# A change to a kernel

A Trainium2 kernel in Tile for eight cores. Each change is traced through the code before it is run; then its result is given, and at the end why.

## The inputs

From the reference program:

~~~python
kernel_name = 'mk_cond_resid_d1_seqx_r4_8c6c49'
_drawn_inputs = setup_float32
def setup_float32(seed: int=0):
    np.random.seed(seed)
    _w = jnp.asarray
    def _rec_inputs():
        import jax
        import jax.numpy as jnp
        _rk = jax.random.key(0)
        x = -0.0002928 + 1 * jax.random.normal(jax.random.fold_in(_rk, 1), (64, 64, 256), jnp.float32)
        _lenS = 64 - jax.random.randint(jax.random.fold_in(_rk, 7), (64,), 0, max(1, 64 // 4) + 1, jnp.int32)
        _lenS2 = 64 - jax.random.randint(jax.random.fold_in(_rk, 8), (64,), 0, max(1, 64 // 4) + 1, jnp.int32)
        cond_256 = -0.106481 + 1.03144 * jax.random.normal(jax.random.fold_in(_rk, 11), (64, 64), jnp.float32)
        return (x, cond_256)
    x, cond_256 = _rec_inputs()
    def _L0_cond_setup():
        import jax, jax.numpy as jnp
        import numpy as np
        TOP_K = 2
        EPS = 1e-06
        B, S, H, G, E, M = (2, 512, 256, 64, 8, 512)
        key = jax.random.key(0)
        ks = jax.random.split(key, 16)
        s_h = 1.0 / np.sqrt(H)
        s_g = 1.0 / np.sqrt(G)
        s_m = 1.0 / np.sqrt(M)
        return {'x': jax.random.normal(ks[0], (B, S, H), jnp.float32), 'genre_embed': jax.random.normal(ks[1], (B, 1, G), jnp.float32), 'rms_w': jnp.ones((H,), jnp.float32), 'wg_W': jax.random.normal(ks[2], (H, E), jnp.float32) * s_h, 'wg_b': jnp.zeros((E,), jnp.float32), 'gg_W': jax.random.normal(ks[3], (G, E), jnp.float32) * s_g, 'gg_b': jnp.zeros((E,), jnp.float32), 'W1': jax.random.normal(ks[4], (E, H, M), jnp.float32) * s_h, 'b1': jnp.zeros((E, M), jnp.float32), 'W2': jax.random.normal(ks[5], (E, M, M), jnp.float32) * s_m, 'b2': jnp.zeros((E, M), jnp.float32), 'W3': jax.random.normal(ks[6], (E, M, H), jnp.float32) * s_m, 'b3': jnp.zeros((E, H), jnp.float32)}
    _L0_cond_all = _L0_cond_setup()
    _L0_cond_in = {k: v for k, v in _L0_cond_all.items() if k in ('rms_w', 'wg_W', 'wg_b', 'gg_W', 'gg_b', 'W1', 'b1', 'W2', 'b2', 'W3', 'b3')}
    del _L0_cond_all
    return {'x': x, 'cond_256': cond_256, 'L0_cond_rms_w': _L0_cond_in['rms_w'], 'L0_cond_wg_W': _L0_cond_in['wg_W'], 'L0_cond_wg_b': _L0_cond_in['wg_b'], 'L0_cond_gg_W': _L0_cond_in['gg_W'], 'L0_cond_gg_b': _L0_cond_in['gg_b'], 'L0_cond_W1': _L0_cond_in['W1'], 'L0_cond_b1': _L0_cond_in['b1'], 'L0_cond_W2': _L0_cond_in['W2'], 'L0_cond_b2': _L0_cond_in['b2'], 'L0_cond_W3': _L0_cond_in['W3'], 'L0_cond_b3': _L0_cond_in['b3']}
def setup_float32(seed=0):
    import zlib
    import numpy as np
    out = dict(_drawn_inputs(seed))
    spreads = {'L0_cond_rms_w': (1.0, 0.2),
     'L0_cond_wg_b': (0.0, 0.1),
     'L0_cond_gg_b': (0.0, 0.1),
     'L0_cond_b1': (0.0, 0.32),
     'L0_cond_b2': (0.0, 0.1),
     'L0_cond_b3': (0.0, 0.1)}
    factors = {}
    for name, (base, spread) in spreads.items():
        noise = np.random.default_rng([zlib.crc32(name.encode()), seed]).standard_normal(out[name].shape)
        drawn = base * np.exp(spread * noise) if base else spread * noise
        out[name] = jnp.asarray(drawn.astype(out[name].dtype))
    for name, factor in factors.items():
        out[name] = (out[name] * factor).astype(out[name].dtype)
    return out
def setup_inputs():
    return {k: jnp.asarray(v).astype(jnp.bfloat16) for k, v in setup_float32(0).items()}
~~~

## The kernel

This version passes the check below.

~~~python
from contextlib import ExitStack
from concourse import mybir
from concourse.masks import make_identity
from concourse.libnrt import (
    PhysicalAddress, get_dma_mask_from_physical, logical_to_physical_core_id)
BF = mybir.dt.bfloat16
F32 = mybir.dt.float32
I32 = mybir.dt.int32
U16 = mybir.dt.uint16
ALU = mybir.AluOpType
AF = mybir.ActivationFunctionType
AX = mybir.AxisListType
E, H, M, G = 8, 256, 512, 64
TT = 4
CAP = 64
GROUPS = [list(range(8))]
NF = 4
NH = E - NF
NU = NF + 2 * NH
ALL, HA, HB = (0, 4), (0, 2), (2, 4)
UNITS = [(e, ALL) for e in range(NF)] + [(e, HA) for e in range(NF, E)] + [(e, HB) for e in range(NF, E)]
def input_shard_spec():
    return {"x": (None, ("core_a", "core_b", "hbm"), None)}
def kernel(tc, ins, outs):
    nc = tc.nc
    out = outs[0]
    x = ins["x"]
    cond = ins["cond_256"]
    rms = ins["L0_cond_rms_w"]
    wgW, wgb = ins["L0_cond_wg_W"], ins["L0_cond_wg_b"]
    ggW, ggb = ins["L0_cond_gg_W"], ins["L0_cond_gg_b"]
    W1, b1 = ins["L0_cond_W1"], ins["L0_cond_b1"]
    W2, b2 = ins["L0_cond_W2"], ins["L0_cond_b2"]
    W3, b3 = ins["L0_cond_W3"], ins["L0_cond_b3"]
    with (
        tc.sbuf_pool(name="const", bufs=1) as cp,
        tc.sbuf_pool(name="work", bufs=2) as wp,
        tc.psum_pool(name="acc", bufs=1) as accp,
        tc.psum_pool(name="mm", bufs=4) as mmp,
        tc.psum_pool(name="tp", bufs=2) as tpp,
        nc.allow_non_contiguous_dma("small parameter loads"),
        ExitStack() as stack,
    ):
        x_sb = cp.tile([128, TT, H], BF, name="x_sb")
        nc.sync.dma_start(out=x_sb[0:64], in_=x[:, 0:TT, :])
        nc.scalar.dma_start(out=x_sb[64:128], in_=x[:, TT:2 * TT, :])
        wrm = cp.tile([128, 2], F32, name="wrm")
        nc.vector.memset(wrm[:], 0.0)
        nc.scalar.activation(wrm[:, 1:2], wrm[:, 0:1], AF.Exp)
        cond_sb = cp.tile([64, G], BF, name="cond_sb")
        nc.scalar.dma_start(out=cond_sb[:], in_=cond[:, :])
        wg_sb = cp.tile([128, 2, E], BF, name="wg_sb")
        nc.sync.dma_start(out=wg_sb[:], in_=wgW.rearrange("(k p) e -> p k e", p=128))
        w1 = [cp.tile([128, 2, M], BF, name=f"w1_{e}") for e in range(E)]
        w2 = [cp.tile([128, 4, M], BF, name=f"w2_{e}") for e in range(E)]
        w3 = [cp.tile([128, 4, H], BF, name=f"w3_{e}") for e in range(E)]
        prm = cp.tile([80, 128], BF, name="prm")
        for e in range(E):
            nc.sync.dma_start(out=w1[e][:], in_=W1[e].rearrange("(k p) m -> p k m", p=128))
            if e == 0:
                nc.sync.dma_start(out=prm[0:32, :], in_=b1.rearrange("e (t p) -> (e t) p", p=128))
                nc.sync.dma_start(out=prm[32:64, :], in_=b2.rearrange("e (t p) -> (e t) p", p=128))
                nc.sync.dma_start(out=prm[64:80, :], in_=b3.rearrange("e (t p) -> (e t) p", p=128))
            nc.sync.dma_start(out=w2[e][:], in_=W2[e].rearrange("(k p) m -> p k m", p=128))
            nc.sync.dma_start(out=w3[e][:], in_=W3[e].rearrange("(k p) m -> p k m", p=128))
        ident = cp.tile([128, 128], BF, name="ident")
        make_identity(nc, ident[:])
        gg_sb = cp.tile([G + 2, E], BF, name="gg_sb")
        rms_sb = cp.tile([128, 2], BF, name="rms_sb")
        nc.gpsimd.dma_start(out=rms_sb[:], in_=rms.rearrange("(k p) -> p k", p=128))
        nc.gpsimd.dma_start(out=gg_sb[0:G, :], in_=ggW[:, :])
        nc.gpsimd.dma_start(out=gg_sb[G:G + 1, :], in_=wgb.rearrange("(o e) -> o e", o=1))
        nc.gpsimd.dma_start(out=gg_sb[G + 1:G + 2, :], in_=ggb.rearrange("(o e) -> o e", o=1))
        mhalf = cp.tile([128, TT], F32, name="mhalf")
        nc.vector.memset(mhalf[:], -0.5)
        tri = cp.tile([128, 128], BF, name="tri")
        nc.gpsimd.memset(tri[:], 1.0)
        nc.gpsimd.affine_select(
            out=tri[:], in_=tri[:], compare_op=ALU.is_gt, fill=0.0, base=0,
            pattern=[[1, 128]], channel_multiplier=-1,
        )
        ones = cp.tile([128, 128], BF, name="ones")
        nc.vector.memset(ones[:], 1.0)
        io_i = cp.tile([128, CAP], I32, name="io_i")
        nc.gpsimd.iota(io_i[:], pattern=[[1, CAP]], base=1, channel_multiplier=0)
        io64 = cp.tile([128, CAP], BF, name="io64")
        nc.vector.tensor_copy(io64[:], io_i[:])
        io8 = cp.tile([128, E], F32, name="io8")
        nc.vector.tensor_scalar(io8[:], io_i[:, 0:E], -1.0, None, op0=ALU.add)
        yT = []
        for i in range(2):
            yT.append([])
            for hh in range(2):
                t = cp.tile([128, TT, 128], BF, name=f"yT{i}{hh}")
                nc.vector.memset(t[:], 0.0)
                yT[i].append(t)
        engs = {"pe": nc.tensor, "act": nc.scalar, "dve": nc.vector}
        creg, nreg = {}, {}
        for nm, eng in engs.items():
            c = {v: eng.alloc_register(f"{nm}_c{v}") for v in (1, 128, CAP, TT, 2)}
            for v, r in c.items():
                eng.reg_mov(r, v)
            creg[nm] = c
            nreg[nm] = [eng.alloc_register(f"{nm}_n{u}") for u in range(NU)]
        ss = cp.tile([128, TT], F32, name="ss")
        junk = cp.tile([128, TT, H], F32, name="junk")
        for t in range(TT):
            if t % 2 == 0:
                nc.scalar.activation(junk[:, t, :], x_sb[:, t, :], AF.Square, accum_out=ss[:, t:t + 1])
            else:
                nc.vector.scalar_tensor_tensor(
                    junk[:, t, :], x_sb[:, t, :], 1.0, x_sb[:, t, :],
                    op0=ALU.mult, op1=ALU.mult, accum_out=ss[:, t:t + 1])
        ms = cp.tile([128, TT], F32, name="ms")
        nc.gpsimd.tensor_scalar(ms[:], ss[:], 1.0 / H, 1e-6, op0=ALU.mult, op1=ALU.add)
        rstd = cp.tile([128, TT], F32, name="rstd")
        nc.gpsimd.tensor_tensor(rstd[:], ms[:], mhalf[:], op=ALU.pow)
        wf = cp.tile([128, 2, E], F32, name="wf")
        nc.vector.tensor_tensor(wf[:], wg_sb[:], rms_sb[:].unsqueeze(2).to_broadcast([128, 2, E]), op=ALU.mult)
        whl = cp.tile([128, 2, 2, E], BF, name="whl")
        nc.vector.tensor_copy(whl[:, :, 0, :], wf[:])
        nc.vector.tensor_tensor(whl[:, :, 1, :], wf[:], whl[:, :, 0, :], op=ALU.subtract)
        xT_ps = tpp.tile([128, TT, 2, 128], BF, name="xT_ps", tag="tp")
        for t in range(TT):
            for k in range(2):
                nc.tensor.transpose(xT_ps[:, t, k, :], x_sb[:, t, k * 128:(k + 1) * 128], ident[:])
        xT = cp.tile([128, TT, 2, 128], BF, name="xT")
        nc.vector.tensor_copy(xT[:, 0:2], xT_ps[:, 0:2])
        nc.scalar.copy(xT[:, 2:4], xT_ps[:, 2:4])
        cT_ps = tpp.tile([64, 64], BF, name="cT_ps", tag="tp")
        nc.tensor.transpose(cT_ps[:], cond_sb[:], ident[0:64, 0:64])
        cT = cp.tile([G + 2, 2, 64], BF, name="cT")
        nc.vector.memset(cT[G:G + 2], 1.0)
        nc.vector.tensor_copy(cT[0:G, 0, :], cT_ps[:])
        nc.scalar.copy(cT[0:G, 1, :], cT_ps[:])
        gl_ps = mmp.tile([128, E], F32, name="gl_ps", tag="mm")
        nc.tensor.matmul(gl_ps[:], lhsT=cT[:].rearrange("g a b -> g (a b)"), rhs=gg_sb[:], start=True, stop=True)
        gl = cp.tile([128, E], F32, name="gl")
        nc.vector.tensor_copy(gl[:], gl_ps[:])
        lg_ps = mmp.tile([128, TT, E], F32, name="lg_ps", tag="mm")
        for t in range(TT):
            i = 0
            for k in range(2):
                for hl in range(2):
                    nc.tensor.matmul(lg_ps[:, t, :], lhsT=xT[:, t, k, :], rhs=whl[:, k, hl, :],
                                     start=(i == 0), stop=(i == 3))
                    i += 1
        lgs = cp.tile([128, TT, E], F32, name="lgs")
        nc.vector.tensor_tensor(lgs[:], lg_ps[:], rstd[:].unsqueeze(2).to_broadcast([128, TT, E]), op=ALU.mult)
        logit = cp.tile([128, TT, E], F32, name="logit")
        nc.vector.tensor_tensor(logit[:], lgs[:], gl[:].unsqueeze(1).to_broadcast([128, TT, E]), op=ALU.add)
        m8 = cp.tile([128, TT, 8], F32, name="m8")
        idx = cp.tile([128, TT, 8], U16, name="idx")
        for t in range(TT):
            nc.vector.max(m8[:, t, :], logit[:, t, :])
        for t in range(TT):
            nc.vector.max_index(idx[:, t, :], m8[:, t, :], logit[:, t, :])
        eq = cp.tile([128, TT, 2, E], BF, name="eq")
        nc.vector.tensor_tensor(
            eq[:], idx[:, :, 0:2].unsqueeze(3).to_broadcast([128, TT, 2, E]),
            io8[:].unsqueeze(1).unsqueeze(1).to_broadcast([128, TT, 2, E]), op=ALU.is_equal)
        mask = cp.tile([128, TT, E], BF, name="mask")
        nc.vector.tensor_tensor(mask[:], eq[:, :, 0, :], eq[:, :, 1, :], op=ALU.add)
        cum_ps = mmp.tile([128, 2, TT * E], F32, name="cum_ps", tag="mm")
        mflat = mask[:].rearrange("p t e -> p (t e)")
        nc.tensor.matmul(cum_ps[:, 0, :], lhsT=tri[:], rhs=mflat, start=True, stop=True)
        nc.tensor.matmul(cum_ps[:, 1, :], lhsT=ones[:], rhs=mflat, start=True, stop=True)
        valm = cp.tile([128, TT, E], BF, name="valm")
        nc.vector.scalar_tensor_tensor(
            valm[:].rearrange("p t e -> p (t e)"), cum_ps[:, 0, :], 1.0, mflat, op0=ALU.add, op1=ALU.mult)
        ncnt = cp.tile([128, NU], F32, name="ncnt")
        cnt_te = cum_ps[:, 1, :].rearrange("p (t e) -> p e t", t=TT)
        nc.vector.tensor_reduce(ncnt[:, 0:NF], cnt_te[:, 0:NF, :], axis=AX.X, op=ALU.max)
        nc.vector.tensor_reduce(ncnt[:, NF:NF + NH], cnt_te[:, NF:E, 0:2], axis=AX.X, op=ALU.max)
        nc.vector.tensor_reduce(ncnt[:, NF + NH:NU], cnt_te[:, NF:E, 2:4], axis=AX.X, op=ALU.max)
        ncl = cp.tile([128, NU], I32, name="ncl")
        nc.vector.tensor_scalar(ncl[:], ncnt[:], float(CAP), 1.0, op0=ALU.min, op1=ALU.max)
        dl = cp.tile([128, TT, E], F32, name="dl")
        nc.gpsimd.tensor_tensor(dl[:], logit[:], m8[:, :, 0:1].to_broadcast([128, TT, E]), op=ALU.subtract)
        ex = cp.tile([128, TT, E], F32, name="ex")
        nc.scalar.activation(ex[:], dl[:], AF.Exp)
        sm = cp.tile([128, TT], F32, name="sm")
        nc.vector.tensor_reduce(sm[:], ex[:], axis=AX.X, op=ALU.add)
        rs = cp.tile([128, TT], F32, name="rs")
        nc.vector.reciprocal(rs[:], sm[:])
        cwu = cp.tile([128, TT, E], F32, name="cwu")
        nc.gpsimd.tensor_tensor(cwu[:], ex[:], mask[:], op=ALU.mult)
        cw = cp.tile([128, TT, E], BF, name="cw")
        nc.gpsimd.tensor_tensor(cw[:], cwu[:], rs[:].unsqueeze(2).to_broadcast([128, TT, E]), op=ALU.mult)
        prm_ps = tpp.tile([128, 80], BF, name="prm_ps", tag="tp")
        nc.tensor.transpose(prm_ps[:], prm[:], ident[0:80, 0:80])
        bias = cp.tile([128, 80], F32, name="bias")
        nc.vector.tensor_copy(bias[:], prm_ps[:])
        acc = accp.tile([128, TT, H], F32, name="acc")
        for b in range(2):
            nc.tensor.matmul(acc[:, 2 * b:2 * b + 2, :].rearrange("p t h -> p (t h)"), lhsT=ident[:],
                             rhs=x_sb[:, 2 * b:2 * b + 2, :].rearrange("p t h -> p (t h)"),
                             start=True, stop=False, skip_group_check=True)
        def load_widths(lo):
            for nm, eng in engs.items():
                eng.reg_load(nreg[nm][lo:lo + 4], ncl[0:1, lo:lo + 4])
        def shapes(nm, eng, u):
            return eng.shape_register(2 * (u % 8)), eng.shape_register(2 * (u % 8) + 1)
        def set_width(u):
            t0, t1 = UNITS[u][1]
            for nm, eng in engs.items():
                c = creg[nm]
                nv = nreg[nm][u]
                eng.move_shape(list(shapes(nm, eng, u)),
                               [[(c[1], nv), (c[128], c[t1 - t0]), (c[1], c[1]), (c[1], c[1])],
                                [(c[1], nv), (c[CAP], c[t1 - t0]), (c[1], c[1]), (c[1], c[1])]])
        def evac(on_act, o, osh, i, bcol, u, relu):
            eng = nc.scalar if on_act else nc.vector
            sh = shapes(None, eng, u)
            o, i = o.shape_from_register(sh[osh]), i.shape_from_register(sh[1])
            if on_act:
                nc.scalar.activation(o, i, AF.Relu if relu else AF.Identity, bias=bcol)
            elif relu:
                nc.vector.tensor_scalar(o, i, bcol, 0.0, op0=ALU.add, op1=ALU.max)
            else:
                nc.vector.tensor_scalar(o, i, bcol, None, op0=ALU.add)
        xgs, Pws, h1s, h2s, PTs, yss = {}, {}, {}, {}, {}, {}
        def sel(p):
            P = wp.tile([128, TT, 2, CAP], BF, name="P")
            nc.vector.tensor_tensor(
                P[:], valm[:, :, 2 * p:2 * p + 2].unsqueeze(3).to_broadcast([128, TT, 2, CAP]),
                io64[:].unsqueeze(1).unsqueeze(1).to_broadcast([128, TT, 2, CAP]), op=ALU.is_equal)
            Pw = wp.tile([128, TT, 2, CAP], BF, name="Pw")
            nc.gpsimd.tensor_tensor(
                Pw[:], P[:], cw[:, :, 2 * p:2 * p + 2].unsqueeze(3).to_broadcast([128, TT, 2, CAP]), op=ALU.mult)
            Pws[p] = (P, Pw)
        def disp(p, ts):
            P = Pws[p][0]
            n = ts[1] - ts[0]
            xg = []
            if n == TT:
                for k in range(2):
                    d_ps = tpp.tile([128, TT, 128], F32, name="d_ps", tag="tp")
                    for t in range(*ts):
                        nc.tensor.matmul(d_ps[:, t, :], lhsT=x_sb[:, t, k * 128:(k + 1) * 128],
                                         rhs=P[:, t, :, :].rearrange("p e c -> p (e c)"), start=True, stop=True)
                    g = wp.tile([128, TT, 128], BF, name=f"xg{k}")
                    (nc.vector.tensor_copy if k == 0 else nc.scalar.copy)(g[:], d_ps[:])
                    xg.append(g[:])
            else:
                d_ps = tpp.tile([128, 2, 2, 128], F32, name="d_ps", tag="tp")
                for k in range(2):
                    for t in range(*ts):
                        nc.tensor.matmul(d_ps[:, k, t - ts[0], :], lhsT=x_sb[:, t, k * 128:(k + 1) * 128],
                                         rhs=P[:, t, :, :].rearrange("p e c -> p (e c)"), start=True, stop=True)
                g = wp.tile([128, 2, 2, 128], BF, name="xgh")
                (nc.vector.tensor_copy if p % 2 == 0 else nc.scalar.copy)(g[:], d_ps[:])
                xg = [g[:, 0], g[:, 1]]
            xgs[p, ts] = xg
        def l1(u):
            e, ts = UNITS[u]
            n, sh = ts[1] - ts[0], shapes(None, nc.tensor, u)
            xg, e2 = xgs[e // 2, ts], e % 2
            h1s[u] = []
            for mt in range(4):
                hp = mmp.tile([128, n, CAP], F32, name="hp", tag="mm")
                for k in range(2):
                    nc.tensor.matmul(hp[:].shape_from_register(sh[1]), lhsT=w1[e][:, k, mt * 128:(mt + 1) * 128],
                                     rhs=xg[k][:, :, e2 * CAP:(e2 + 1) * CAP].shape_from_register(sh[0]),
                                     start=(k == 0), stop=(k == 1))
                h1 = wp.tile([128, n, CAP], BF, name=f"h1_{mt}_{n}")
                evac(mt % 2 == 0, h1[:], 1, hp[:], bias[:, e * 4 + mt:e * 4 + mt + 1], u, True)
                h1s[u].append(h1)
        def l2(u):
            e, ts = UNITS[u]
            n, sh = ts[1] - ts[0], shapes(None, nc.tensor, u)
            h1 = h1s[u]
            h2s[u] = []
            for mt in range(4):
                hp = mmp.tile([128, n, CAP], F32, name="hp", tag="mm")
                for k in range(4):
                    nc.tensor.matmul(hp[:].shape_from_register(sh[1]), lhsT=w2[e][:, k, mt * 128:(mt + 1) * 128],
                                     rhs=h1[k][:].shape_from_register(sh[1]), start=(k == 0), stop=(k == 3))
                h2 = wp.tile([128, n, CAP], BF, name=f"h2_{mt}_{n}")
                evac(mt % 2 == 0, h2[:], 1, hp[:], bias[:, 32 + e * 4 + mt:32 + e * 4 + mt + 1], u, True)
                h2s[u].append(h2)
        def l3(u):
            e, ts = UNITS[u]
            n, sh = ts[1] - ts[0], shapes(None, nc.tensor, u)
            h2, p, e2 = h2s[u], e // 2, e % 2
            for hh in range(2):
                yp = mmp.tile([128, n, CAP], F32, name="hp", tag="mm")
                for k in range(4):
                    nc.tensor.matmul(yp[:].shape_from_register(sh[1]), lhsT=w3[e][:, k, hh * 128:(hh + 1) * 128],
                                     rhs=h2[k][:].shape_from_register(sh[1]), start=(k == 0), stop=(k == 3))
                evac(hh == 0, yT[p % 2][hh][:, ts[0]:ts[1], e2 * CAP:(e2 + 1) * CAP], 0, yp[:],
                     bias[:, 64 + e * 2 + hh:64 + e * 2 + hh + 1], u, False)
        def pwt(p, ts):
            Pw = Pws[p][1]
            n = ts[1] - ts[0]
            pt_ps = tpp.tile([128, n, 128], BF, name="pt_ps", tag="tp")
            for t in range(*ts):
                nc.tensor.transpose(pt_ps[:, t - ts[0], :], Pw[:, t].rearrange("p e c -> p (e c)"), ident[:])
            PT = wp.tile([128, n, 128], BF, name=f"PT{n}")
            nc.scalar.copy(PT[:], pt_ps[:])
            PTs[p, ts] = PT
        def yst(p, ts):
            n = ts[1] - ts[0]
            ys_ps = tpp.tile([128, n, H], BF, name="ys_ps", tag="tp")
            for t in range(*ts):
                for hh in range(2):
                    nc.tensor.transpose(ys_ps[:, t - ts[0], hh * 128:(hh + 1) * 128], yT[p % 2][hh][:, t, :], ident[:])
            h = n // 2
            ya = wp.tile([128, h, H], BF, name=f"ya{n}")
            yb = wp.tile([128, h, H], BF, name=f"yb{n}")
            nc.vector.tensor_copy(ya[:], ys_ps[:, 0:h])
            nc.scalar.copy(yb[:], ys_ps[:, h:n])
            yss[p, ts] = (ya, yb)
        def comb(p, ts):
            h = (ts[1] - ts[0]) // 2
            for t in range(*ts):
                i = t - ts[0]
                nc.tensor.matmul(acc[:, t, :], lhsT=PTs[p, ts][:, i, :], rhs=yss[p, ts][i // h][:, i % h, :],
                                 start=False, stop=(p == NP - 1), skip_group_check=True)
        NP = E // 2
        every = {}
        def result(ts):
            t0, t1 = ts
            w = (t1 - t0) * H
            ob = cp.tile([128, w], BF, name=f"ob{t0}")
            src = acc[:, t0:t1].rearrange("p t h -> p (t h)")
            nc.vector.tensor_copy(ob[:, 0:w // 2], src[:, 0:w // 2])
            nc.scalar.copy(ob[:, w // 2:w], src[:, w // 2:w])
            ev = every[t0]
            sem = cc.sems[t0 // 2]
            for arm in tc.SwitchCoreId([mybir.EngineType.Pool]):
                rank = arm.logical % 8
                peers = [logical_to_physical_core_id(arm.logical - rank + r, arm.node_id_4) for r in range(8)]
                masks = [get_dma_mask_from_physical(peers[r], peers[0]) for r in range(8)]
                if rank:
                    dst = PhysicalAddress.from_phys(peers[0], node_id=arm.node_id_4)
                    cc.remote_dma(ev[:, rank, :], ob[:], remote_sem=sem, pid=dst.pnc,
                                  routing_id=dst.rid, dma_engine_mask=masks[rank])
                else:
                    if t0 == 0:
                        cc.wait_entry_barrier(synchronizes=[])
                    cc.wait_inc(sem, sum(bin(m).count("1") for m in masks[1:]), acquire=[ev[:]])
            o = out.rearrange("b (r g t) d -> g b r t d", r=8, g=2)
            for g in range(2):
                nc.sync.dma_start(out=o[g][:, 0, t0:t1, :].rearrange("b t d -> b (t d)"), in_=ob[g * 64:(g + 1) * 64, :])
            for g in range(2):
                nc.sync.dma_start(out=o[g][:, 1:8, t0:t1, :].rearrange("b r t d -> b r (t d)"),
                                  in_=ev[g * 64:(g + 1) * 64, 1:8, :])
        for t0, w in ((0, 2), (2, 2)):
            every[t0] = cp.tile([128, 8, w * H], BF, name=f"every{t0}")
            nc.gpsimd.memset(every[t0][:], 0.0)
        def group(u):
            return UNITS[u][0] // 2, UNITS[u][1]
        cc = stack.enter_context(tc.collective(
            replica_groups=GROUPS, shared_outs=[every[0][:], every[2][:]], sems=2))
        with tc.manual_schedule(engines={mybir.EngineType.PE}):
            for lo in range(0, NU, 4):
                load_widths(lo)
            sel(0)
            disp(*group(0))
            set_width(0)
            l1(0)
            set_width(1)
            for u in range(-1, NU):
                if u + 2 < NU:
                    l1(u + 2)
                if u + 3 < NU:
                    if (u + 3) % 2 == 0:
                        p, ts = group(u + 3)
                        if ts != HB:
                            sel(p)
                        disp(p, ts)
                    set_width(u + 3)
                if u > 0 and u % 2 == 0:
                    yst(*group(u - 1))
                if u >= 0:
                    l3(u)
                if u >= 0 and u % 2 == 0:
                    pwt(*group(u))
                if u + 1 < NU:
                    l2(u + 1)
                if u > 0 and u % 2 == 0:
                    comb(*group(u - 1))
                    if group(u - 1) == (NP - 1, HA):
                        result(HA)
            yst(*group(NU - 1))
            comb(*group(NU - 1))
        result(HB)
~~~

## The check

Each version is built for the chip and then run in the instruction-level simulator with its race detector on. The run must end, and the outputs must be finite and agree with the reference within bounds. A version can fail by a data race, a semaphore race, a deadlock, NaN or inf, wrong values, a read of memory that it has not written, or a refusal by the build. The simulator fills memory that was never written with NaN and refuses most reads of bytes that still belong to an earlier tile. Tile gives a tile its slot at its first write; tiles of one tag take their slots in the order in which the code first writes them, while other ready work may be reordered; a deadlock over slots is found when the kernel is built. The race detector takes semaphore waits and drains, with what follows from them, as order. Queue order serves between TensorE's matmuls and transposes, except in the row-tile case below; on another engine it does not order a compute instruction's write after an earlier compute instruction's read, whatever the distance. It also counts as data races, when nothing orders them, two engines on one PSUM bank and 32-partition quadrant, reads included; two matmuls from different row tiles of one tiling mode into one bank and quadrant; and two Pool instructions in which different Q7 cores both read or both write the same 16 partitions, the cores being counted from each operand's start partition. A wait on an engine's compute instruction covers its earlier compute instructions. Most reads of SBUF or PSUM bytes last written under another tensor's name are refused, padding included.

## Change 1, to the kernel above

~~~diff
--- before.py
+++ after.py
@@ -14,7 +14,7 @@
 TT = 4
 CAP = 64
 GROUPS = [list(range(8))]
-NF = 4
+NF = 6
 NH = E - NF
 NU = NF + 2 * NH
 ALL, HA, HB = (0, 4), (0, 2), (2, 4)
@@ -36,25 +36,34 @@
         tc.sbuf_pool(name="const", bufs=1) as cp,
         tc.sbuf_pool(name="work", bufs=2) as wp,
         tc.psum_pool(name="acc", bufs=1) as accp,
-        tc.psum_pool(name="mm", bufs=4) as mmp,
-        tc.psum_pool(name="tp", bufs=2) as tpp,
+        tc.psum_pool(name="ps", bufs=6) as psp,
         nc.allow_non_contiguous_dma("small parameter loads"),
         ExitStack() as stack,
     ):
+        ET = mybir.EngineType
+        start = stack.enter_context(ExitStack())
+        start.enter_context(tc.manual_schedule(engines={ET.PE, ET.DVE, ET.Activation, ET.Pool}))
         x_sb = cp.tile([128, TT, H], BF, name="x_sb")
-        nc.sync.dma_start(out=x_sb[0:64], in_=x[:, 0:TT, :])
-        nc.scalar.dma_start(out=x_sb[64:128], in_=x[:, TT:2 * TT, :])
+        nc.sync.dma_start(out=x_sb[:].rearrange("p t d -> p (t d)"), in_=x.rearrange("b (g t) d -> (b g) (t d)", g=2))
+        ident = cp.tile([128, 128], BF, name="ident")
+        make_identity(nc, ident[:])
         wrm = cp.tile([128, 2], F32, name="wrm")
         nc.vector.memset(wrm[:], 0.0)
         nc.scalar.activation(wrm[:, 1:2], wrm[:, 0:1], AF.Exp)
         cond_sb = cp.tile([64, G], BF, name="cond_sb")
-        nc.scalar.dma_start(out=cond_sb[:], in_=cond[:, :])
+        gg_sb = cp.tile([G + 2, E], BF, name="gg_sb")
         wg_sb = cp.tile([128, 2, E], BF, name="wg_sb")
+        rms_sb = cp.tile([128, 2], BF, name="rms_sb")
+        prm = cp.tile([80, 128], BF, name="prm")
+        nc.sync.dma_start(out=cond_sb[:], in_=cond[:, :])
         nc.sync.dma_start(out=wg_sb[:], in_=wgW.rearrange("(k p) e -> p k e", p=128))
+        nc.gpsimd.dma_start(out=gg_sb[G:G + 1, :], in_=wgb.rearrange("(o e) -> o e", o=1))
+        nc.sync.dma_start(out=rms_sb[:], in_=rms.rearrange("(k p) -> p k", p=128))
+        nc.gpsimd.dma_start(out=gg_sb[G + 1:G + 2, :], in_=ggb.rearrange("(o e) -> o e", o=1))
+        nc.sync.dma_start(out=gg_sb[0:G, :], in_=ggW[:, :])
         w1 = [cp.tile([128, 2, M], BF, name=f"w1_{e}") for e in range(E)]
         w2 = [cp.tile([128, 4, M], BF, name=f"w2_{e}") for e in range(E)]
         w3 = [cp.tile([128, 4, H], BF, name=f"w3_{e}") for e in range(E)]
-        prm = cp.tile([80, 128], BF, name="prm")
         for e in range(E):
             nc.sync.dma_start(out=w1[e][:], in_=W1[e].rearrange("(k p) m -> p k m", p=128))
             if e == 0:
@@ -63,37 +72,6 @@
                 nc.sync.dma_start(out=prm[64:80, :], in_=b3.rearrange("e (t p) -> (e t) p", p=128))
             nc.sync.dma_start(out=w2[e][:], in_=W2[e].rearrange("(k p) m -> p k m", p=128))
             nc.sync.dma_start(out=w3[e][:], in_=W3[e].rearrange("(k p) m -> p k m", p=128))
-        ident = cp.tile([128, 128], BF, name="ident")
-        make_identity(nc, ident[:])
-        gg_sb = cp.tile([G + 2, E], BF, name="gg_sb")
-        rms_sb = cp.tile([128, 2], BF, name="rms_sb")
-        nc.gpsimd.dma_start(out=rms_sb[:], in_=rms.rearrange("(k p) -> p k", p=128))
-        nc.gpsimd.dma_start(out=gg_sb[0:G, :], in_=ggW[:, :])
-        nc.gpsimd.dma_start(out=gg_sb[G:G + 1, :], in_=wgb.rearrange("(o e) -> o e", o=1))
-        nc.gpsimd.dma_start(out=gg_sb[G + 1:G + 2, :], in_=ggb.rearrange("(o e) -> o e", o=1))
-        mhalf = cp.tile([128, TT], F32, name="mhalf")
-        nc.vector.memset(mhalf[:], -0.5)
-        tri = cp.tile([128, 128], BF, name="tri")
-        nc.gpsimd.memset(tri[:], 1.0)
-        nc.gpsimd.affine_select(
-            out=tri[:], in_=tri[:], compare_op=ALU.is_gt, fill=0.0, base=0,
-            pattern=[[1, 128]], channel_multiplier=-1,
-        )
-        ones = cp.tile([128, 128], BF, name="ones")
-        nc.vector.memset(ones[:], 1.0)
-        io_i = cp.tile([128, CAP], I32, name="io_i")
-        nc.gpsimd.iota(io_i[:], pattern=[[1, CAP]], base=1, channel_multiplier=0)
-        io64 = cp.tile([128, CAP], BF, name="io64")
-        nc.vector.tensor_copy(io64[:], io_i[:])
-        io8 = cp.tile([128, E], F32, name="io8")
-        nc.vector.tensor_scalar(io8[:], io_i[:, 0:E], -1.0, None, op0=ALU.add)
-        yT = []
-        for i in range(2):
-            yT.append([])
-            for hh in range(2):
-                t = cp.tile([128, TT, 128], BF, name=f"yT{i}{hh}")
-                nc.vector.memset(t[:], 0.0)
-                yT[i].append(t)
         engs = {"pe": nc.tensor, "act": nc.scalar, "dve": nc.vector}
         creg, nreg = {}, {}
         for nm, eng in engs.items():
@@ -102,72 +80,121 @@
                 eng.reg_mov(r, v)
             creg[nm] = c
             nreg[nm] = [eng.alloc_register(f"{nm}_n{u}") for u in range(NU)]
+        ones = cp.tile([128, 128], BF, name="ones")
+        nc.vector.memset(ones[:], 1.0)
+        cT = cp.tile([G + 2, 64, 2], BF, name="cT")
+        nc.vector.memset(cT[G:G + 2], 1.0)
+        yT = []
+        for i in range(2):
+            yT.append([])
+            for hh in range(2):
+                t = cp.tile([128, TT, 128], BF, name=f"yT{i}{hh}")
+                nc.vector.memset(t[:], 0.0)
+                yT[i].append(t)
+        tri = cp.tile([128, 128], BF, name="tri")
+        nc.gpsimd.affine_select(
+            out=tri[:], in_=ones[:], compare_op=ALU.is_gt, fill=0.0, base=0,
+            pattern=[[1, 128]], channel_multiplier=-1,
+        )
+        io_i = cp.tile([128, CAP], I32, name="io_i")
+        nc.gpsimd.iota(io_i[:], pattern=[[1, CAP]], base=1, channel_multiplier=0)
+        mhalf = cp.tile([128, TT], F32, name="mhalf")
+        nc.gpsimd.memset(mhalf[:], -0.5)
+        io64 = cp.tile([128, CAP], BF, name="io64")
+        nc.gpsimd.tensor_copy(io64[:], io_i[:])
+        io8 = cp.tile([128, E], F32, name="io8")
+        nc.gpsimd.tensor_scalar(io8[:], io_i[:, 0:E], -1.0, None, op0=ALU.add)
         ss = cp.tile([128, TT], F32, name="ss")
-        junk = cp.tile([128, TT, H], F32, name="junk")
-        for t in range(TT):
-            if t % 2 == 0:
-                nc.scalar.activation(junk[:, t, :], x_sb[:, t, :], AF.Square, accum_out=ss[:, t:t + 1])
-            else:
-                nc.vector.scalar_tensor_tensor(
-                    junk[:, t, :], x_sb[:, t, :], 1.0, x_sb[:, t, :],
-                    op0=ALU.mult, op1=ALU.mult, accum_out=ss[:, t:t + 1])
+        junk = [cp.tile([128, H], F32, name=f"junk{t}") for t in range(TT)]
+        xT = [cp.tile([128, 2, 2, 128], BF, name=f"xT{i}") for i in range(2)]
+        xT_ps = []
+        for i in range(2):
+            xp = psp.tile([128, 2, 2, 128], BF, name="xp", tag="ps")
+            for t in range(2):
+                for k in range(2):
+                    nc.tensor.transpose(xp[:, t, k, :], x_sb[:, 2 * i + t, k * 128:(k + 1) * 128], ident[:])
+            xT_ps.append(xp)
+        cT_ps = psp.tile([64, 64], BF, name="cT_ps", tag="ps")
+        nc.tensor.transpose(cT_ps[:], cond_sb[:], ident[0:64, 0:64])
+        def square_act(t):
+            nc.scalar.activation(junk[t][:], x_sb[:, t, :], AF.Square, accum_out=ss[:, t:t + 1])
+        def square_dve(t):
+            nc.vector.scalar_tensor_tensor(
+                junk[t][:], x_sb[:, t, :], 1.0, x_sb[:, t, :], op0=ALU.mult, op1=ALU.mult, accum_out=ss[:, t:t + 1])
+        square_act(0)
+        square_dve(1)
+        nc.vector.tensor_copy(xT[0][:], xT_ps[0][:])
+        wf = cp.tile([128, 2, E], F32, name="wf")
+        whl = cp.tile([128, 2, 2, E], BF, name="whl")
+        nc.gpsimd.tensor_tensor(wf[:], wg_sb[:], rms_sb[:].unsqueeze(2).to_broadcast([128, 2, E]), op=ALU.mult)
+        nc.gpsimd.tensor_copy(whl[:, :, 0, :], wf[:])
+        nc.gpsimd.tensor_tensor(whl[:, :, 1, :], wf[:], whl[:, :, 0, :], op=ALU.subtract)
+        square_act(2)
+        square_dve(3)
+        nc.scalar.copy(xT[1][:], xT_ps[1][:])
+        nc.vector.tensor_copy(cT[0:G], cT_ps[:].unsqueeze(2).to_broadcast([64, 64, 2]))
         ms = cp.tile([128, TT], F32, name="ms")
-        nc.gpsimd.tensor_scalar(ms[:], ss[:], 1.0 / H, 1e-6, op0=ALU.mult, op1=ALU.add)
+        nc.vector.tensor_scalar(ms[:], ss[:], 1.0 / H, 1e-6, op0=ALU.mult, op1=ALU.add)
         rstd = cp.tile([128, TT], F32, name="rstd")
         nc.gpsimd.tensor_tensor(rstd[:], ms[:], mhalf[:], op=ALU.pow)
-        wf = cp.tile([128, 2, E], F32, name="wf")
-        nc.vector.tensor_tensor(wf[:], wg_sb[:], rms_sb[:].unsqueeze(2).to_broadcast([128, 2, E]), op=ALU.mult)
-        whl = cp.tile([128, 2, 2, E], BF, name="whl")
-        nc.vector.tensor_copy(whl[:, :, 0, :], wf[:])
-        nc.vector.tensor_tensor(whl[:, :, 1, :], wf[:], whl[:, :, 0, :], op=ALU.subtract)
-        xT_ps = tpp.tile([128, TT, 2, 128], BF, name="xT_ps", tag="tp")
-        for t in range(TT):
-            for k in range(2):
-                nc.tensor.transpose(xT_ps[:, t, k, :], x_sb[:, t, k * 128:(k + 1) * 128], ident[:])
-        xT = cp.tile([128, TT, 2, 128], BF, name="xT")
-        nc.vector.tensor_copy(xT[:, 0:2], xT_ps[:, 0:2])
-        nc.scalar.copy(xT[:, 2:4], xT_ps[:, 2:4])
-        cT_ps = tpp.tile([64, 64], BF, name="cT_ps", tag="tp")
-        nc.tensor.transpose(cT_ps[:], cond_sb[:], ident[0:64, 0:64])
-        cT = cp.tile([G + 2, 2, 64], BF, name="cT")
-        nc.vector.memset(cT[G:G + 2], 1.0)
-        nc.vector.tensor_copy(cT[0:G, 0, :], cT_ps[:])
-        nc.scalar.copy(cT[0:G, 1, :], cT_ps[:])
-        gl_ps = mmp.tile([128, E], F32, name="gl_ps", tag="mm")
-        nc.tensor.matmul(gl_ps[:], lhsT=cT[:].rearrange("g a b -> g (a b)"), rhs=gg_sb[:], start=True, stop=True)
-        gl = cp.tile([128, E], F32, name="gl")
-        nc.vector.tensor_copy(gl[:], gl_ps[:])
-        lg_ps = mmp.tile([128, TT, E], F32, name="lg_ps", tag="mm")
+        lg_ps = psp.tile([128, TT, E], F32, name="lg_ps", tag="ps")
         for t in range(TT):
             i = 0
             for k in range(2):
                 for hl in range(2):
-                    nc.tensor.matmul(lg_ps[:, t, :], lhsT=xT[:, t, k, :], rhs=whl[:, k, hl, :],
+                    nc.tensor.matmul(lg_ps[:, t, :], lhsT=xT[t // 2][:, t % 2, k, :], rhs=whl[:, k, hl, :],
                                      start=(i == 0), stop=(i == 3))
                     i += 1
+        gl_ps = psp.tile([128, E], F32, name="gl_ps", tag="ps")
+        nc.tensor.matmul(gl_ps[:], lhsT=cT[:].rearrange("g a b -> g (a b)"), rhs=gg_sb[:], start=True, stop=True)
+        prm_ps = psp.tile([128, 80], BF, name="prm_ps", tag="ps")
+        nc.tensor.transpose(prm_ps[:], prm[:], ident[0:80, 0:80])
+        acc = [accp.tile([128, 2, H], F32, name=f"acc{i}") for i in range(2)]
+        for b in range(2):
+            nc.tensor.matmul(acc[b][:].rearrange("p t h -> p (t h)"), lhsT=ident[:],
+                             rhs=x_sb[:, 2 * b:2 * b + 2, :].rearrange("p t h -> p (t h)"),
+                             start=True, stop=False, skip_group_check=True)
         lgs = cp.tile([128, TT, E], F32, name="lgs")
         nc.vector.tensor_tensor(lgs[:], lg_ps[:], rstd[:].unsqueeze(2).to_broadcast([128, TT, E]), op=ALU.mult)
         logit = cp.tile([128, TT, E], F32, name="logit")
-        nc.vector.tensor_tensor(logit[:], lgs[:], gl[:].unsqueeze(1).to_broadcast([128, TT, E]), op=ALU.add)
+        nc.vector.tensor_tensor(logit[:], lgs[:], gl_ps[:].unsqueeze(1).to_broadcast([128, TT, E]), op=ALU.add)
         m8 = cp.tile([128, TT, 8], F32, name="m8")
         idx = cp.tile([128, TT, 8], U16, name="idx")
         for t in range(TT):
             nc.vector.max(m8[:, t, :], logit[:, t, :])
         for t in range(TT):
             nc.vector.max_index(idx[:, t, :], m8[:, t, :], logit[:, t, :])
-        eq = cp.tile([128, TT, 2, E], BF, name="eq")
+        dl = cp.tile([128, TT, E], F32, name="dl")
+        nc.gpsimd.tensor_tensor(dl[:], logit[:], m8[:, :, 0:1].to_broadcast([128, TT, E]), op=ALU.subtract)
+        ex = cp.tile([128, TT, E], F32, name="ex")
+        nc.scalar.activation(ex[:], dl[:], AF.Exp)
+        eq = cp.tile([128, 2, TT, E], BF, name="eq")
         nc.vector.tensor_tensor(
-            eq[:], idx[:, :, 0:2].unsqueeze(3).to_broadcast([128, TT, 2, E]),
-            io8[:].unsqueeze(1).unsqueeze(1).to_broadcast([128, TT, 2, E]), op=ALU.is_equal)
+            eq[:], idx[:, :, 0:2].rearrange("p t j -> p j t").unsqueeze(3).to_broadcast([128, 2, TT, E]),
+            io8[:].unsqueeze(1).unsqueeze(1).to_broadcast([128, 2, TT, E]), op=ALU.is_equal)
         mask = cp.tile([128, TT, E], BF, name="mask")
-        nc.vector.tensor_tensor(mask[:], eq[:, :, 0, :], eq[:, :, 1, :], op=ALU.add)
-        cum_ps = mmp.tile([128, 2, TT * E], F32, name="cum_ps", tag="mm")
+        nc.vector.tensor_tensor(mask[:], eq[:, 0], eq[:, 1], op=ALU.add)
+        cum_ps = psp.tile([128, 2, TT * E], F32, name="cum_ps", tag="ps")
+        for i, m in enumerate((tri, ones)):
+            for j in range(2):
+                nc.tensor.matmul(cum_ps[:, i, :], lhsT=m[:], rhs=eq[:, j].rearrange("p t e -> p (t e)"),
+                                 start=(j == 0), stop=(j == 1))
         mflat = mask[:].rearrange("p t e -> p (t e)")
-        nc.tensor.matmul(cum_ps[:, 0, :], lhsT=tri[:], rhs=mflat, start=True, stop=True)
-        nc.tensor.matmul(cum_ps[:, 1, :], lhsT=ones[:], rhs=mflat, start=True, stop=True)
         valm = cp.tile([128, TT, E], BF, name="valm")
         nc.vector.scalar_tensor_tensor(
             valm[:].rearrange("p t e -> p (t e)"), cum_ps[:, 0, :], 1.0, mflat, op0=ALU.add, op1=ALU.mult)
+        def build_P(P, p, t0, t1):
+            n = t1 - t0
+            nc.vector.tensor_tensor(
+                P[:, t0:t1], valm[:, t0:t1, 2 * p:2 * p + 2].unsqueeze(3).to_broadcast([128, n, 2, CAP]),
+                io64[:].unsqueeze(1).unsqueeze(1).to_broadcast([128, n, 2, CAP]), op=ALU.is_equal)
+        def build_Pw(p, P):
+            Pw = wp.tile([128, TT, 2, CAP], BF, name="Pw")
+            nc.gpsimd.tensor_tensor(
+                Pw[:], P[:], cw[:, :, 2 * p:2 * p + 2].unsqueeze(3).to_broadcast([128, TT, 2, CAP]), op=ALU.mult)
+            return Pw
+        P0 = wp.tile([128, TT, 2, CAP], BF, name="P")
+        build_P(P0, 0, 0, 2)
         ncnt = cp.tile([128, NU], F32, name="ncnt")
         cnt_te = cum_ps[:, 1, :].rearrange("p (t e) -> p e t", t=TT)
         nc.vector.tensor_reduce(ncnt[:, 0:NF], cnt_te[:, 0:NF, :], axis=AX.X, op=ALU.max)
@@ -175,10 +202,22 @@
         nc.vector.tensor_reduce(ncnt[:, NF + NH:NU], cnt_te[:, NF:E, 2:4], axis=AX.X, op=ALU.max)
         ncl = cp.tile([128, NU], I32, name="ncl")
         nc.vector.tensor_scalar(ncl[:], ncnt[:], float(CAP), 1.0, op0=ALU.min, op1=ALU.max)
-        dl = cp.tile([128, TT, E], F32, name="dl")
-        nc.gpsimd.tensor_tensor(dl[:], logit[:], m8[:, :, 0:1].to_broadcast([128, TT, E]), op=ALU.subtract)
-        ex = cp.tile([128, TT, E], F32, name="ex")
-        nc.scalar.activation(ex[:], dl[:], AF.Exp)
+        build_P(P0, 0, 2, 4)
+        xg0 = [wp.tile([128, TT, 128], BF, name=f"xg{k}") for k in range(2)]
+        dps = {}
+        for i in range(2):
+            for k in range(2):
+                d_ps = psp.tile([128, 2, 128], F32, name="d_ps0", tag="ps")
+                for t in range(2):
+                    nc.tensor.matmul(d_ps[:, t, :], lhsT=x_sb[:, 2 * i + t, k * 128:(k + 1) * 128],
+                                     rhs=P0[:, 2 * i + t, :, :].rearrange("p e c -> p (e c)"), start=True, stop=True)
+                dps[i, k] = d_ps
+        bias = cp.tile([128, 80], F32, name="bias")
+        nc.scalar.copy(bias[:], prm_ps[:])
+        nc.scalar.copy(xg0[0][:, 0:2], dps[0, 0][:])
+        nc.scalar.copy(xg0[1][:, 0:2], dps[0, 1][:])
+        nc.vector.tensor_copy(xg0[0][:, 2:4], dps[1, 0][:])
+        nc.scalar.copy(xg0[1][:, 2:4], dps[1, 1][:])
         sm = cp.tile([128, TT], F32, name="sm")
         nc.vector.tensor_reduce(sm[:], ex[:], axis=AX.X, op=ALU.add)
         rs = cp.tile([128, TT], F32, name="rs")
@@ -187,18 +226,10 @@
         nc.gpsimd.tensor_tensor(cwu[:], ex[:], mask[:], op=ALU.mult)
         cw = cp.tile([128, TT, E], BF, name="cw")
         nc.gpsimd.tensor_tensor(cw[:], cwu[:], rs[:].unsqueeze(2).to_broadcast([128, TT, E]), op=ALU.mult)
-        prm_ps = tpp.tile([128, 80], BF, name="prm_ps", tag="tp")
-        nc.tensor.transpose(prm_ps[:], prm[:], ident[0:80, 0:80])
-        bias = cp.tile([128, 80], F32, name="bias")
-        nc.vector.tensor_copy(bias[:], prm_ps[:])
-        acc = accp.tile([128, TT, H], F32, name="acc")
-        for b in range(2):
-            nc.tensor.matmul(acc[:, 2 * b:2 * b + 2, :].rearrange("p t h -> p (t h)"), lhsT=ident[:],
-                             rhs=x_sb[:, 2 * b:2 * b + 2, :].rearrange("p t h -> p (t h)"),
-                             start=True, stop=False, skip_group_check=True)
         def load_widths(lo):
             for nm, eng in engs.items():
-                eng.reg_load(nreg[nm][lo:lo + 4], ncl[0:1, lo:lo + 4])
+                hi = min(lo + 4, NU)
+                eng.reg_load(nreg[nm][lo:hi], ncl[0:1, lo:hi])
         def shapes(nm, eng, u):
             return eng.shape_register(2 * (u % 8)), eng.shape_register(2 * (u % 8) + 1)
         def set_width(u):
@@ -222,12 +253,8 @@
         xgs, Pws, h1s, h2s, PTs, yss = {}, {}, {}, {}, {}, {}
         def sel(p):
             P = wp.tile([128, TT, 2, CAP], BF, name="P")
-            nc.vector.tensor_tensor(
-                P[:], valm[:, :, 2 * p:2 * p + 2].unsqueeze(3).to_broadcast([128, TT, 2, CAP]),
-                io64[:].unsqueeze(1).unsqueeze(1).to_broadcast([128, TT, 2, CAP]), op=ALU.is_equal)
-            Pw = wp.tile([128, TT, 2, CAP], BF, name="Pw")
-            nc.gpsimd.tensor_tensor(
-                Pw[:], P[:], cw[:, :, 2 * p:2 * p + 2].unsqueeze(3).to_broadcast([128, TT, 2, CAP]), op=ALU.mult)
+            build_P(P, p, 0, TT)
+            Pw = build_Pw(p, P)
             Pws[p] = (P, Pw)
         def disp(p, ts):
             P = Pws[p][0]
@@ -235,7 +262,7 @@
             xg = []
             if n == TT:
                 for k in range(2):
-                    d_ps = tpp.tile([128, TT, 128], F32, name="d_ps", tag="tp")
+                    d_ps = psp.tile([128, TT, 128], F32, name="d_ps", tag="ps")
                     for t in range(*ts):
                         nc.tensor.matmul(d_ps[:, t, :], lhsT=x_sb[:, t, k * 128:(k + 1) * 128],
                                          rhs=P[:, t, :, :].rearrange("p e c -> p (e c)"), start=True, stop=True)
@@ -243,7 +270,7 @@
                     (nc.vector.tensor_copy if k == 0 else nc.scalar.copy)(g[:], d_ps[:])
                     xg.append(g[:])
             else:
-                d_ps = tpp.tile([128, 2, 2, 128], F32, name="d_ps", tag="tp")
+                d_ps = psp.tile([128, 2, 2, 128], F32, name="d_ps", tag="ps")
                 for k in range(2):
                     for t in range(*ts):
                         nc.tensor.matmul(d_ps[:, k, t - ts[0], :], lhsT=x_sb[:, t, k * 128:(k + 1) * 128],
@@ -258,7 +285,7 @@
             xg, e2 = xgs[e // 2, ts], e % 2
             h1s[u] = []
             for mt in range(4):
-                hp = mmp.tile([128, n, CAP], F32, name="hp", tag="mm")
+                hp = psp.tile([128, n, CAP], F32, name="hp", tag="ps")
                 for k in range(2):
                     nc.tensor.matmul(hp[:].shape_from_register(sh[1]), lhsT=w1[e][:, k, mt * 128:(mt + 1) * 128],
                                      rhs=xg[k][:, :, e2 * CAP:(e2 + 1) * CAP].shape_from_register(sh[0]),
@@ -272,7 +299,7 @@
             h1 = h1s[u]
             h2s[u] = []
             for mt in range(4):
-                hp = mmp.tile([128, n, CAP], F32, name="hp", tag="mm")
+                hp = psp.tile([128, n, CAP], F32, name="hp", tag="ps")
                 for k in range(4):
                     nc.tensor.matmul(hp[:].shape_from_register(sh[1]), lhsT=w2[e][:, k, mt * 128:(mt + 1) * 128],
                                      rhs=h1[k][:].shape_from_register(sh[1]), start=(k == 0), stop=(k == 3))
@@ -284,7 +311,7 @@
             n, sh = ts[1] - ts[0], shapes(None, nc.tensor, u)
             h2, p, e2 = h2s[u], e // 2, e % 2
             for hh in range(2):
-                yp = mmp.tile([128, n, CAP], F32, name="hp", tag="mm")
+                yp = psp.tile([128, n, CAP], F32, name="hp", tag="ps")
                 for k in range(4):
                     nc.tensor.matmul(yp[:].shape_from_register(sh[1]), lhsT=w3[e][:, k, hh * 128:(hh + 1) * 128],
                                      rhs=h2[k][:].shape_from_register(sh[1]), start=(k == 0), stop=(k == 3))
@@ -293,7 +320,7 @@
         def pwt(p, ts):
             Pw = Pws[p][1]
             n = ts[1] - ts[0]
-            pt_ps = tpp.tile([128, n, 128], BF, name="pt_ps", tag="tp")
+            pt_ps = psp.tile([128, n, 128], BF, name="pt_ps", tag="ps")
             for t in range(*ts):
                 nc.tensor.transpose(pt_ps[:, t - ts[0], :], Pw[:, t].rearrange("p e c -> p (e c)"), ident[:])
             PT = wp.tile([128, n, 128], BF, name=f"PT{n}")
@@ -301,7 +328,7 @@
             PTs[p, ts] = PT
         def yst(p, ts):
             n = ts[1] - ts[0]
-            ys_ps = tpp.tile([128, n, H], BF, name="ys_ps", tag="tp")
+            ys_ps = psp.tile([128, n, H], BF, name="ys_ps", tag="ps")
             for t in range(*ts):
                 for hh in range(2):
                     nc.tensor.transpose(ys_ps[:, t - ts[0], hh * 128:(hh + 1) * 128], yT[p % 2][hh][:, t, :], ident[:])
@@ -315,7 +342,7 @@
             h = (ts[1] - ts[0]) // 2
             for t in range(*ts):
                 i = t - ts[0]
-                nc.tensor.matmul(acc[:, t, :], lhsT=PTs[p, ts][:, i, :], rhs=yss[p, ts][i // h][:, i % h, :],
+                nc.tensor.matmul(acc[t // 2][:, t % 2, :], lhsT=PTs[p, ts][:, i, :], rhs=yss[p, ts][i // h][:, i % h, :],
                                  start=False, stop=(p == NP - 1), skip_group_check=True)
         NP = E // 2
         every = {}
@@ -323,7 +350,7 @@
             t0, t1 = ts
             w = (t1 - t0) * H
             ob = cp.tile([128, w], BF, name=f"ob{t0}")
-            src = acc[:, t0:t1].rearrange("p t h -> p (t h)")
+            src = acc[t0 // 2][:].rearrange("p t h -> p (t h)")
             nc.vector.tensor_copy(ob[:, 0:w // 2], src[:, 0:w // 2])
             nc.scalar.copy(ob[:, w // 2:w], src[:, w // 2:w])
             ev = every[t0]
@@ -342,22 +369,24 @@
                     cc.wait_inc(sem, sum(bin(m).count("1") for m in masks[1:]), acquire=[ev[:]])
             o = out.rearrange("b (r g t) d -> g b r t d", r=8, g=2)
             for g in range(2):
-                nc.sync.dma_start(out=o[g][:, 0, t0:t1, :].rearrange("b t d -> b (t d)"), in_=ob[g * 64:(g + 1) * 64, :])
+                nc.scalar.dma_start(out=o[g][:, 0, t0:t1, :].rearrange("b t d -> b (t d)"),
+                                    in_=ob[:].rearrange("(b g) f -> g b f", g=2)[g])
             for g in range(2):
                 nc.sync.dma_start(out=o[g][:, 1:8, t0:t1, :].rearrange("b r t d -> b r (t d)"),
-                                  in_=ev[g * 64:(g + 1) * 64, 1:8, :])
+                                  in_=ev[:].rearrange("(b g) r f -> g b r f", g=2)[g, :, 1:8, :])
         for t0, w in ((0, 2), (2, 2)):
             every[t0] = cp.tile([128, 8, w * H], BF, name=f"every{t0}")
-            nc.gpsimd.memset(every[t0][:], 0.0)
+            nc.gpsimd.memset(every[t0][0:1, 0, 0:2], 0.0)
         def group(u):
             return UNITS[u][0] // 2, UNITS[u][1]
         cc = stack.enter_context(tc.collective(
             replica_groups=GROUPS, shared_outs=[every[0][:], every[2][:]], sems=2))
-        with tc.manual_schedule(engines={mybir.EngineType.PE}):
+        start.close()
+        with tc.manual_schedule(engines={ET.PE}):
             for lo in range(0, NU, 4):
                 load_widths(lo)
-            sel(0)
-            disp(*group(0))
+            Pws[0] = (P0, build_Pw(0, P0))
+            xgs[group(0)] = [xg0[0][:], xg0[1][:]]
             set_width(0)
             l1(0)
             set_width(1)
~~~

### Trace

1. Hunks in order.
- `NF = 6` gives NH=2, NU=10. `UNITS` is 0..5 ALL, 6 and 7 HA, 8 and 9 HB.
- Pools mm(4) and tp(2) become `ps` with 6 bufs. `acc` becomes two tiles.
- A `manual_schedule` over PE, DVE, Activation and Pool covers the start.
- `x_sb` comes from one DMA with partition (b g). Parameter DMAs change queues.
- Constants move between DVE and Pool. `tri` is selected from `ones`, and `cT` becomes `[66, 64, 2]`.
- `xT`, `junk` and their PSUM tiles are split. `wf` and `whl` move to Pool, and `gl` is dropped.
- `eq` is `[128, 2, TT, E]`, and `cum_ps` sums two matmuls per half.
- `P0`, `d_ps0` and `xg0` are built early, `bias` moves to ScalarE, and `load_widths` is clamped.
- `result` uses stride-2 partitions and the scalar queue. The `every` memset shrinks to `[0:1, 0, 0:2]`.

2. Do the unit indices agree? `ncnt[:, 0:6]`, `ncnt[:, 6:8]` and `ncnt[:, 8:10]` cover 10 columns: experts 6 and 7 over t 0:2, then over t 2:4. That matches `UNITS`. `load_widths` runs lo=0, 4, 8 with hi=4, 8, 10, so it stays inside `ncl`. Shape registers use u%8, so unit 8 reuses registers 0 and 1. `set_width(8)` falls at u=5, while unit 0's last code is `l3(0)` at u=0. Closed.

3. PSUM space: each `acc` tile is 2*256*4 = 2048 bytes, one bank, twice. The largest `ps` tiles are `d_ps` (4*128*4 = 2048) and `ys_ps` (4*256*2 = 2048). Six plus two is eight banks, exactly the Trainium skill's count on its PSUM page.

4. Can the six slots deadlock in the fixed start order? The first tiles are xp, xp, cT_ps, lg_ps, gl_ps and prm_ps.
- The seventh, `cum_ps`, can take the first xp slot, read by `tensor_copy(xT[0][:], ...)` earlier in code.
- The four `d_ps0` tiles need xp1, cT_ps, lg_ps and gl_ps. Their readers (`scalar.copy(xT[1]...)`, the cT copy, `lgs`, `logit`) all precede.
- The first `hp` of `l1(0)` follows the `bias` copy, which frees prm_ps.
Each wait points to an earlier line, and each engine runs in code order, so no cycle forms.

5. Main loop, same question. At u=-1: `l1(1)`, `sel(1)`, `disp(1, ALL)`, `l2(0)`. At u=0: `l1(2)` takes h1 slots that `l2(0)` has released. At u=1: `sel(2)` takes P0's slot, whose readers are the d_ps0 matmuls and `build_Pw(0, P0)`. `disp(2)` takes xg0's slot, last read by `l1(1)`. At u=3: `sel(3)` needs Pw of pair 1, read by `pwt` at u=2. At u=5: `disp(3, HB)` takes the second `xgh`. At u=8: `yst`, `pwt(3,HB)`, `comb(3,HA)`, `result(HA)`. The tail does `yst` and `comb` for unit 9. Every wanted slot has its releasing reader earlier in code order.

6. Accumulation: `acc[b]` gets one `start=True` matmul of 512 columns in its own bank, and `comb` adds with `start=False` at `acc[t // 2][:, t % 2, :]`. No other tile shares the bank, so no `first_mm` clears its bits. `cum_ps[:, i, :]` has j=0 start and j=1 add, finished before the next i starts. The second start clears bits, not data, over the bank, as the PSUM page states, and the first half has no further add. `lg_ps` completes each t before the next start.

7. Token layout: `x_sb` partition is 2b+g with tokens 4g..4g+3. `(b g)` merges at a stride of 4*256 and `(t d)` is contiguous. `cT[0:G]` broadcasts each b into two adjacent columns, so the lhsT column is 2b+g as well. Rows 64 and 65 are set to 1 by the memset and meet the two bias rows of `gg_sb`. The same tokens share each t as before, so counts against CAP are unchanged. `out` takes `ob[:].rearrange("(b g) f -> g b f", g=2)[g]`, partitions g, g+2, and so on, which matches.

8. Is a two-partition step legal there? These are DMAs, and the step is in dim 0. The DMA page's warning concerns later dims stepping partitions; r and f remain inside a partition. Closed.

9. Operand legality. `logit` reads one PSUM tensor (`gl_ps`) and one SBUF tensor, within VectorE's limit of one PSUM input. Moved Pool operations read only SBUF: `wg_sb`, `rms_sb`, `io_i`, `ones`, `wf`, `whl`. `ms` and `cT` are on DVE. Pool operands start at partition 0, so the same Q7 core serves each partition throughout. `eq` has three free dims (j, t, e). ScalarE copies PSUM to SBUF. No two-input DVE operation starts its inputs in different quadrants.

10. First writers: `ones` is written before `tri` reads it; `io64` and `io8` after `iota`; `prm` has all 80 rows from three DMAs. `xg0` halves come from four copies, and columns beyond a unit's width are not carried past its shape registers. `yT` is zeroed in full before `yst` reads it whole. `acc0` is read by DVE and ScalarE from one bank in `result`; Tile serializes this same-bank pair of two engines within one tile.

11. The shrunken memset: `nc.gpsimd.memset(every[t0][0:1, 0, 0:2], 0.0)`. Who writes `ev[:, 1:8, :]`? On rank 0, seven `remote_dma` calls write rows 1..7 in full, each `[128, 512]`, and `cc.wait_inc(..., acquire=[ev[:]])` precedes the out DMA. Row 0 is never read. So rank 0's output is complete and finite.

12. On ranks 1..7 nothing writes rows 1..7, yet the out DMA sits outside the arms and copies them, so there it moves the NaN fill. Is that met by the check? In the passing version those ranks write zeros for seven eighths of `out`, which cannot agree with the reference, so the compared output must be rank 0's. The tile is in a `bufs=1` pool under its own name, so the bytes belong to no earlier tile, and the small memset gives it its slot before `shared_outs` names it. Whether the simulator objects to a DMA that merely carries the fill is not shown by printed lines; this stays an open risk.

13. Does the small memset race with arriving remote writes? It touches row 0 only, and remote rows are 1..7, so the bytes are disjoint.

14. Context order: `start.close()` comes after `tc.collective` is entered and before the PE schedule opens, so the two schedules do not overlap. `start=` in matmul calls is a keyword, untouched by the variable `start`.

15. Weighing: slots, banks, layout and accumulation close. The riskiest access is the unwritten `ev` read on ranks 1..7. On the rank whose result counts, it is closed by `cc.wait_inc(sem, ..., acquire=[ev[:]])` after full remote writes. If it did fail, it would be as an unwritten read or NaN. The forecast is a pass, with that doubt.

Verdict before the run: it passes the check (chance of passing: 64 in 100).

### Result

The version read memory that it had not written, or went out of bounds.

~~~text
concourse.bass_interp.WorkerFailure: Worker process crashed during simulation: 4 (exit code 1)
Worker 4 raised RuntimeError: Attempt to read data for sbuf tensor every0_343 (id: 79) accessed memory that's uninitialized
~~~

## Trying a fix

Step 12 found this read as its open risk. Worker 4's `every0_343` is `every[0]`: apart from two elements of partition 0 in row 0, it is unwritten when the second out DMA copies rows 1..7. `every[2]` has the same gap; the full memset supplies both.

~~~diff
--- before.py
+++ after.py
@@ -377,5 +377,5 @@
         for t0, w in ((0, 2), (2, 2)):
             every[t0] = cp.tile([128, 8, w * H], BF, name=f"every{t0}")
-            nc.gpsimd.memset(every[t0][0:1, 0, 0:2], 0.0)
+            nc.gpsimd.memset(every[t0][:], 0.0)
         def group(u):
             return UNITS[u][0] // 2, UNITS[u][1]
~~~

The loop now writes all eight rows of both tiles before `tc.collective` names them, so every rank's out DMA reads defined bytes. The new risk is an overlap with the peers' writes to rows 1..7 on rank 0; the passing kernel has the same full memset ahead of the collective. The bytes per partition do not grow. What remains is a second fault in the reordered start that this crash hid. Chance of passing: 87 in 100.

The patched version passed the check.

The run confirms that a full memset of both tiles before `tc.collective` ends the unwritten read and brings no new fault in the check; the patched version was not run on a chip. It cures the fault and gives up only the change's smaller memset. It also zeroes row 0, which nothing reads. Copying rows 1..7 only on rank 0 was not tested.

## Why change 1 failed

The rule comes from the check's text: a read of memory that the version has not written can fail it, whether or not the bytes matter to the compared result.

Before the change, `nc.gpsimd.memset(every[t0][:], 0.0)` wrote the whole tile on all ranks, while the out DMAs stood outside the arms there too.

The memset gives the stray copies defined bytes rather than removing them. On a chip (not run), rank 0's rows come from seven sends and `acquire=[ev[:]]`; in the failing version ranks 1 to 7 would store leftover SBUF where the passing version stores zeros.

The trace in hindsight. Step 12 went wrong. It reached the deciding fact, "nothing writes rows 1..7, yet the out DMA sits outside the arms", then closed with "Whether the simulator objects to a DMA that merely carries the fill is not shown by printed lines". The check lists "a read of memory that it has not written" as a failure, and exempts neither DMAs nor cores whose output is not compared. One rank's reading is enough.

Step 11 holds for rank 0 only, as it says. Step 15 carried that to the verdict with "On the rank whose result counts", which does not bear on an unwritten read. It did name unwritten read or NaN as the way to fail. The patched version differs in this memset alone and passed, so the check finds no second fault behind this one.

To carry over. When a change shrinks the memset of a receive buffer, list for each core, senders included, which bytes later code outside the arms reads and who writes them; rows filled by remote sends on one rank stay unwritten on the rest.
